# A change to a kernel

A Trainium2 kernel in Tile. Each change is traced through the code before it is run; then its result is given, and at the end why.

## The inputs

From the reference program:

~~~python
kernel_name = 'mk_adaln_ffn_d1_seqx_r4_5d9a81'
~~~

The reference program's inputs, by name, type and shape:

~~~text
x: float32 [32, 256, 256]
fside_BxSxS_0: float32 [32, 256, 256]
itok_B_18_1004: int32 [32]
L0_cond_Wq: float32 [256, 256]
L0_cond_bq: float32 [256]
L0_cond_Wk: float32 [256, 256]
L0_cond_bk: float32 [256]
L0_cond_Wv: float32 [256, 256]
L0_cond_bv: float32 [256]
L0_cond_Wo: float32 [256, 256]
L0_cond_bo: float32 [256]
L0_cond_b_prev: float32 [1, 1, 256]
L0_cond_b_self: float32 [1, 1, 256]
L0_ffn_wqkv: float32 [2, 256, 1536]
L0_ffn_q_scale: float32 [2, 64]
L0_ffn_k_scale: float32 [2, 64]
L0_ffn_wo: float32 [2, 512, 256]
L0_ffn_ln_g: float32 [2, 256]
L0_ffn_ln_b: float32 [2, 256]
L0_ffn_w1: float32 [2, 256, 1364]
L0_ffn_b1: float32 [2, 1364]
L0_ffn_w2: float32 [2, 682, 256]
L0_ffn_b2: float32 [2, 256]
~~~

## The kernel

This version passes the check below.

~~~python
from contextlib import ExitStack
import numpy as np
import concourse.bass as bass
import concourse.tile as tile
from concourse import mybir
from concourse._compat import with_exitstack
F32 = mybir.dt.float32
BF16 = mybir.dt.bfloat16
I32 = mybir.dt.int32
AF = mybir.ActivationFunctionType
ALU = mybir.AluOpType
AX = mybir.AxisListType
PSUM = bass.MemoryType.PSUM
P = 128
S = 256
D = 256
G = 2
T = G * S
NT = T // P
CH, CD = 16, 16
FH, FD = 8, 64
INNER = FH * FD
HID = int(D * 4 * 2 / 3)
NJ = (HID + P - 1) // P
DEPTH = 2
WINDOW = 128
QK_SCALE = 8.0
BIG = 2.0**100
C_ID = 0
C_MASK = C_ID + P
C_IOTA = C_MASK + 3 * P
C_SEL = C_IOTA + S
C_ONE = C_SEL + 8
C_COLS = C_ONE + 2
def shape_constants():
    misc = np.zeros((P, C_COLS), np.float32)
    misc[:, C_ID : C_ID + P] = np.eye(P, dtype=np.float32)
    q, k = np.arange(P)[:, None], np.arange(P)[None, :]
    own = np.where(k > q, -BIG, 0.0)
    before = np.where(q > k, -BIG, 0.0)
    misc[:, C_MASK : C_MASK + 3 * P] = np.concatenate([own, before, own], 1)
    misc[:, C_IOTA : C_IOTA + S] = np.arange(S, dtype=np.float32)
    p = np.arange(P)
    misc[:, C_ONE] = np.where(p % 32 == CD, 1.0, 0.0)
    misc[:, C_ONE + 1] = np.where(p % 32 == CD + 1, 1.0, 0.0)
    for i in range(8):
        misc[CD * i : CD * i + CD, C_SEL + i] = 1.0
    half = np.arange(0, FD, 2, dtype=np.float32)
    inv = (1.0 / np.float32(10000.0) ** (half / np.float32(FD))).astype(np.float32)
    t = np.arange(S, dtype=np.float32)
    freqs = t[:, None] * inv[None, :]
    freqs = np.concatenate([freqs, freqs], 1)
    base = ((half + np.float32(0.4 * FD)) / np.float32(1.4 * FD)).astype(np.float32)
    power = (t - S // 2) / np.float32(WINDOW // 2)
    scale = base[None, :] ** power[:, None]
    scale = np.concatenate([scale, scale], 1)
    cos, sin = np.cos(freqs), np.sin(freqs)
    sin = np.concatenate([-sin[:, : FD // 2], sin[:, FD // 2 :]], 1)
    rope = np.stack(
        [cos * scale * QK_SCALE, sin * scale * QK_SCALE, cos / scale, sin / scale], 1
    )
    return misc, np.ascontiguousarray(rope.astype(np.float32))
@with_exitstack
def tile_kernel(ctx: ExitStack, tc: tile.TileContext, a: dict, out: bass.AP):
    nc = tc.nc
    x, f = a["x"], a["fside_BxSxS_0"]
    B = x.shape[0]
    NG = B // G
    const = ctx.enter_context(tc.tile_pool(name="const", bufs=1))
    w2k = ctx.enter_context(tc.tile_pool(name="w2k", bufs=12))
    w15 = ctx.enter_context(tc.tile_pool(name="w15", bufs=8))
    w4k = ctx.enter_context(tc.tile_pool(name="w4k", bufs=11))
    w8k = ctx.enter_context(tc.tile_pool(name="w8k", bufs=1))
    small = ctx.enter_context(tc.tile_pool(name="small", bufs=4))
    ps = ctx.enter_context(tc.tile_pool(name="ps", bufs=1, space=PSUM))
    banks = {"sc": 4, "mm": 3, "av": 1}
    ncol = iter(range(1 << 30))
    def sb2(shape):
        return w2k.tile(shape, F32, tag="t2", name=f"t2_{next(ncol)}")
    def sb15():
        return w15.tile([P, 3, P], F32, tag="e3", name=f"e3_{next(ncol)}")
    def sb4(shape):
        return w4k.tile(shape, F32, tag="t4", name=f"t4_{next(ncol)}")
    def sb8(shape):
        return w8k.tile(shape, F32, tag="t8", name=f"t8_{next(ncol)}")
    def sm(shape, tag, bufs=4):
        return small.tile(shape, F32, tag=tag, name=f"{tag}_{next(ncol)}", bufs=bufs)
    def bank(tag, shape=(P, 512)):
        return ps.tile(
            list(shape), F32, tag=tag, name=f"{tag}_{next(ncol)}", bufs=banks[tag]
        )
    turn = iter(range(1 << 30))
    def evacuate(dst, src):
        if next(turn) % 2:
            nc.vector.tensor_copy(dst, src)
        else:
            nc.scalar.copy(dst, src)
    def ld(dst, src):
        nc.sync.dma_start(out=dst, in_=src)
    def load_sequence(n):
        t = [sb2([P, 2, D]) for _ in range(2)]
        for dst, src in zip(t, (f, x)):
            ld(dst, src[n].rearrange("(t p) d -> p t d", p=P))
        return t
    misc = const.tile([P, C_COLS], F32, name="misc")
    ld(misc, a["c_misc"])
    loaded = {0: load_sequence(0)}
    ident = misc[:, C_ID : C_ID + P]
    mask = misc[:, C_MASK : C_MASK + 3 * P]
    sel = misc[:, C_SEL : C_SEL + 8]
    mean_w = const.tile([P, P], F32, name="mean_w")
    nc.vector.memset(mean_w, 1.0 / D)
    minus_half = const.tile([P, 2 * FH], F32, name="minus_half")
    nc.vector.memset(minus_half, -0.5)
    wq = const.tile([P, 2, D], F32, name="wq")
    ld(wq, a["L0_cond_Wq"].rearrange("(c p) e -> p c e", p=P))
    wk = const.tile([P, 2, D], F32, name="wk")
    ld(wk, a["L0_cond_Wk"].rearrange("(c p) e -> p c e", p=P))
    wv = const.tile([P, 2, D], F32, name="wv")
    ld(wv, a["L0_cond_Wv"].rearrange("(c p) e -> p c e", p=P))
    wo = const.tile([P, 2, D], F32, name="wo")
    ld(wo, a["L0_cond_Wo"].rearrange("(c p) e -> p c e", p=P))
    bv = const.tile([P, D], F32, name="bv")
    ld(bv, a["L0_cond_bv"].partition_broadcast(P))
    lens_i = const.tile([B, 1], I32, name="lens_i")
    ld(lens_i, a["itok_B_18_1004"].rearrange("(b c) -> b c", c=1))
    lens = const.tile([B, 1], F32, name="lens")
    nc.vector.tensor_copy(lens, lens_i)
    iota = sb2([B, S])
    ld(iota, a["c_misc"][0:B, C_IOTA : C_IOTA + S])
    behind = const.tile([B, S], F32, name="behind")
    nc.vector.tensor_scalar(behind, iota, lens, -BIG, ALU.is_ge, ALU.mult)
    with nc.allow_non_contiguous_dma(reason="vectors, once"):
        def column(src, name, cols):
            t = const.tile([P, cols], F32, name=name)
            ld(t, src.rearrange("(c p) -> p c", p=P))
            return t
        bo = column(a["L0_cond_bo"], "bo", 2)
        b_prev = column(a["L0_cond_b_prev"].rearrange("a b d -> (a b d)"), "b_prev", 2)
        b_self = column(a["L0_cond_b_self"].rearrange("a b d -> (a b d)"), "b_self", 2)
        bq = column(a["L0_cond_bq"], "bq", 2)
        bk = column(a["L0_cond_bk"], "bk", 2)
        lg, lb, b2, b1 = [], [], [], []
        full = HID // P
        for l in range(DEPTH):
            lg.append(column(a["L0_ffn_ln_g"][l], f"lg{l}", 2))
            lb.append(column(a["L0_ffn_ln_b"][l], f"lb{l}", 2))
            b2.append(column(a["L0_ffn_b2"][l], f"b2{l}", 2))
            t = const.tile([P, 2, NJ], F32, name=f"b1{l}")
            nc.vector.memset(t, 0.0)
            for i in range(2):
                v = a["L0_ffn_b1"][l, i * HID : (i + 1) * HID]
                ld(t[:, i, 0:full], v[0 : full * P].rearrange("(c p) -> p c", p=P))
                if HID > full * P:
                    ld(
                        t[0 : HID - full * P, i, full : full + 1],
                        v[full * P : HID].rearrange("(p c) -> p c", c=1),
                    )
            b1.append(t)
    pb = bank("mm")
    for n, (w, b) in enumerate(((wq, b_self), (wk, b_self), (wk, b_prev))):
        for j in range(2):
            for c in range(2):
                nc.tensor.matmul(
                    pb[:, 2 * n + j : 2 * n + j + 1],
                    lhsT=w[:, c, j * P : (j + 1) * P],
                    rhs=b[:, c : c + 1],
                    start=(c == 0),
                    stop=(c == 1),
                )
    bias_q = const.tile([P, 2], F32, name="bias_q")
    nc.vector.tensor_tensor(bias_q, pb[:, 0:2], bq, ALU.add)
    bias_ks = const.tile([P, 2], F32, name="bias_ks")
    nc.vector.tensor_tensor(bias_ks, pb[:, 2:4], bk, ALU.add)
    bias_kp = const.tile([P, 2], F32, name="bias_kp")
    nc.vector.tensor_tensor(bias_kp, pb[:, 4:6], bk, ALU.add)
    qh = const.tile([P, G, 4, S], F32, name="qh")
    kh = const.tile([P, G, 4, S], F32, name="kh")
    vh = const.tile([P, G, 2, CH, 32], F32, name="vh")
    for t, col in ((qh, 0), (kh, 1)):
        nc.gpsimd.tensor_copy(
            t.rearrange("p b g t -> p (b g t)"),
            misc[:, C_ONE + col : C_ONE + col + 1].to_broadcast([P, 4 * T]),
        )
    nc.gpsimd.memset(vh, 0.0)
    nc.gpsimd.memset(vh[:, :, :, :, CD : CD + 1], 1.0)
    rope0 = sb2([P, 2, 4, FD])
    ld(rope0, a["c_rope"].rearrange("(t p) j d -> p t j d", p=P))
    wqkv, wout, w1, w2, rope = [], [], [], [], []
    for l in range(DEPTH):
        t = const.tile([P, 2, 3 * INNER], F32, name=f"wqkv{l}")
        ld(t, a["L0_ffn_wqkv"][l].rearrange("(c p) e -> p c e", p=P))
        wqkv.append(t)
        t = const.tile([P, INNER // P, D], F32, name=f"wout{l}")
        ld(t, a["L0_ffn_wo"][l].rearrange("(c p) e -> p c e", p=P))
        wout.append(t)
        t = const.tile([P, 2, 2 * HID], F32, name=f"w1{l}")
        ld(t, a["L0_ffn_w1"][l].rearrange("(c p) e -> p c e", p=P))
        w1.append(t)
        t = const.tile([P, NJ, D], F32, name=f"w2{l}")
        ld(t[:, 0:full, :], a["L0_ffn_w2"][l, 0 : full * P].rearrange("(c p) e -> p c e", p=P))
        if HID > full * P:
            ld(t[0 : HID - full * P, full, :], a["L0_ffn_w2"][l, full * P : HID])
        w2.append(t)
        r = const.tile([P, 2, 4, FD], F32, name=f"rope{l + 1}")
        h = FD // 2
        for n, name in enumerate(("q_scale", "k_scale")):
            sc = small.tile([P, FD], F32, tag="qks", name=f"{name}{l}", bufs=2)
            ld(sc, a[f"L0_ffn_{name}"][l].partition_broadcast(P))
            for t in range(2):
                nc.vector.tensor_tensor(
                    r[:, t, 2 * n, :], rope0[:, t, 2 * n, :], sc, ALU.mult
                )
                for to, of in ((slice(0, h), slice(h, FD)), (slice(h, FD), slice(0, h))):
                    nc.vector.tensor_tensor(
                        r[:, t, 2 * n + 1, to], rope0[:, t, 2 * n + 1, to], sc[:, of], ALU.mult
                    )
        rope.append(r)
        pb = bank("mm", (P, 2, NJ))
        for i in range(2):
            for j in range(NJ):
                m = min(P, HID - j * P)
                e0 = i * HID + j * P
                for c in range(2):
                    nc.tensor.matmul(
                        pb[:m, i, j : j + 1],
                        lhsT=w1[l][:, c, e0 : e0 + m],
                        rhs=lb[l][:, c : c + 1],
                        start=(c == 0),
                        stop=(c == 1),
                    )
        for j0, j1 in ((0, full), (full, NJ)):
            m = min(P, HID - j0 * P)
            part = b1[l][:m, :, j0:j1]
            nc.vector.tensor_tensor(part, part, pb[:m, :, j0:j1], ALU.add)
    stream = [const.tile([P, 2, G, S + 1], F32, name=f"stream{i}") for i in range(2)]
    for t in stream:
        nc.vector.memset(t[:, :, :, 0:1], 0.0)
    THIN, DENSE = 0, 1
    def projected(w, j, src):
        pm = bank("mm", (P, S))
        for c in range(2):
            nc.tensor.matmul(
                pm,
                lhsT=w[:, c, j * P : (j + 1) * P],
                rhs=src[:, c, :],
                start=(c == 0),
                stop=(c == 1),
            )
        return pm
    def turned_tiles(src):
        dst = sb2([P, 2, S])
        pt = bank("sc", (P, 2, S))
        for c in range(2):
            for t in range(2):
                nc.tensor.transpose(
                    pt[:, c, t * P : (t + 1) * P], src[:, t, c * P : (c + 1) * P], ident
                )
        evacuate(dst, pt)
        return dst
    def prepared(p, b, kept):
        n = G * p + b
        ft, xt = loaded.pop(n)
        if n + 1 < B:
            loaded[n + 1] = load_sequence(n + 1)
        for i in range(4):
            r = 32 * i + CD
            ld(
                kh[r : r + 1, b, :, :],
                behind[n : n + 1, :].unsqueeze(1).to_broadcast([1, 4, S]),
            )
        yield THIN, 0.65
        fT = turned_tiles(ft)
        yield THIN, 0.65
        xT = turned_tiles(xt)
        qc, kc, prod = sb2([P, 2, S]), sb2([P, 2, S]), sb2([P, 2, S])
        def spread(dst, src):
            for m in range(8):
                r = 32 * (m % 4)
                ld(dst[r : r + CD, b, m // 4 :: 2, :], src[CD * m : CD * m + CD, :, :])
        for j in range(2):
            yield DENSE, 0.86
            pm = projected(wq, j, fT)
            nc.scalar.activation(qc[:, j, :], pm, AF.Identity, bias=bias_q[:, j : j + 1])
        spread(qh, qc)
        for j in range(2):
            yield DENSE, 0.86
            pm = projected(wk, j, xT)
            nc.scalar.activation(kc[:, j, :], pm, AF.Identity, bias=bias_kp[:, j : j + 1])
        spread(kh, kc)
        for j in range(2):
            yield DENSE, 0.86
            pm = projected(wk, j, fT)
            nc.vector.scalar_tensor_tensor(
                prod[:, j, :], pm, bias_ks[:, j : j + 1], qc[:, j, :], ALU.add, ALU.mult
            )
        vs = sb2([P, 2, D])
        for t in range(2):
            yield DENSE, 1.72
            pm = bank("mm")
            for i, src in enumerate((xT, fT)):
                for c in range(2):
                    nc.tensor.matmul(
                        pm[:, i * D : (i + 1) * D],
                        lhsT=src[:, c, t * P : (t + 1) * P],
                        rhs=wv[:, c, :],
                        start=(c == 0),
                        stop=(c == 1),
                    )
            nc.vector.tensor_tensor(
                vh[:, b, t, :, 0:CD],
                pm[:, 0:D].rearrange("p (h d) -> p h d", h=CH),
                bv.rearrange("p (h d) -> p h d", h=CH),
                ALU.add,
            )
            nc.vector.tensor_tensor(vs[:, t, :], pm[:, D : 2 * D], bv, ALU.add)
        yield THIN, 1.2
        pf = bank("mm", (P, 2, CH))
        for t in range(2):
            for j in range(2):
                nc.tensor.matmul(
                    pf[:, t, 8 * j : 8 * j + 8],
                    lhsT=prod[:, j, t * P : (t + 1) * P],
                    rhs=sel,
                    start=True,
                    stop=True,
                )
        nself = sm([P, 2, CH], "nself", 2)
        nc.vector.tensor_scalar(nself, pf, -0.25, None, ALU.mult)
        kept[b] = vs, nself
    def attended(p, b, kept, res):
        vs, nself = kept.pop(b)
        mx = sm([P, 2, CH], "mx", 2)
        for h0 in range(0, CH, 2):
            yield THIN, 0.45
            sc = [bank("sc", (P, 2, S)) for _ in range(2)]
            for t in range(2):
                for n in range(2):
                    g, r = (h0 + n) // 4, 32 * ((h0 + n) % 4)
                    nc.tensor.matmul(
                        sc[n][:, t, :],
                        lhsT=qh[r : r + CD + 1, b, g, t * P : (t + 1) * P],
                        rhs=kh[r : r + CD + 1, b, g, :],
                        start=True,
                        stop=True,
                    )
            for n in range(2):
                nc.vector.tensor_reduce(mx[:, :, h0 + n], sc[n], AX.X, ALU.max)
        nm = sm([P, 2, CH], "nm", 2)
        nc.vector.scalar_tensor_tensor(nm, mx, -0.25, nself, ALU.mult, ALU.min)
        es = sm([P, 2, CH], "es", 2)
        nc.gpsimd.tensor_tensor(es, nm, nself, ALU.subtract)
        nc.scalar.activation(es, es, AF.Exp)
        yield THIN, 0.4
        pt = bank("sc", (P, 2, P))
        for t in range(2):
            nc.tensor.transpose(pt[0:CH, t, :], nm[:, t, :], ident)
        rows = sm([CH, S], "rows", 1)
        nc.scalar.activation(
            rows, pt[0:CH].rearrange("h t q -> h (t q)"), AF.Copy, scale=4.0
        )
        for i in range(4):
            r = 32 * i + CD + 1
            ld(qh[r : r + 1, b, :, :], rows[i::4, :])
        oh = sb4([P, 4, S])
        def weights(g):
            eT = []
            for h0 in range(0, 4, 2):
                sc = [bank("sc", (P, 2, S)) for _ in range(2)]
                for k in range(2):
                    for n in range(2):
                        r = 32 * (h0 + n)
                        nc.tensor.matmul(
                            sc[n][:, k, :],
                            lhsT=kh[r : r + CD + 2, b, g, k * P : (k + 1) * P],
                            rhs=qh[r : r + CD + 2, b, g, :],
                            start=True,
                            stop=True,
                        )
                for n in range(2):
                    e = sb2([P, 2, S])
                    nc.scalar.activation(e, sc[n], AF.Exp, scale=0.25)
                    eT.append(e)
            return eT
        def weighed(g, eT):
            acc = bank("av", (P, S))
            for k in range(2):
                for i in range(4):
                    nc.tensor.matmul(
                        acc[32 * i : 32 * i + 32, :],
                        lhsT=vh[:, b, k, 4 * g + i, :],
                        rhs=eT[i][:, k, :],
                        start=(k == 0),
                        stop=(k == 1),
                    )
            evacuate(oh[:, g, :], acc)
        eT = {}
        for g in range(5):
            if g < 4:
                yield THIN, 0.9
                eT[g] = weights(g)
            if g:
                yield THIN, 0.9
                weighed(g - 1, eT.pop(g - 1))
        at = sb2([P, 2, D])
        for t in range(2):
            yield THIN, 0.65
            pt = bank("sc", (P, 4, P))
            for g in range(4):
                nc.tensor.transpose(pt[:, g, :], oh[:, g, t * P : (t + 1) * P], ident)
            o = pt.rearrange("p g (i r) -> p (g i) r", r=32)
            den = sm([P, CH], "den")
            nc.vector.tensor_tensor(den, o[:, :, CD], es[:, t, :], ALU.add)
            nc.vector.reciprocal(den, den)
            tv = sb2([P, CH, CD])
            nc.gpsimd.tensor_tensor(
                tv,
                vs[:, t, :].rearrange("p (h d) -> p h d", h=CH),
                es[:, t, :].unsqueeze(2).to_broadcast([P, CH, CD]),
                ALU.mult,
            )
            nc.vector.tensor_tensor(tv, tv, o[:, :, 0:CD], ALU.add)
            nc.gpsimd.tensor_tensor(
                at[:, t, :].rearrange("p (h d) -> p h d", h=CH),
                tv,
                den.unsqueeze(2).to_broadcast([P, CH, CD]),
                ALU.mult,
            )
        yield THIN, 0.65
        aT = turned_tiles(at)
        for e in range(2):
            yield DENSE, 0.86
            pm = projected(wo, e, aT)
            nc.scalar.activation(
                res[:, e, b, 1:], pm, AF.Identity, bias=bo[:, e : e + 1]
            )
    def attention(l, res):
        def shifted(c, t):
            b, w = divmod(t, 2)
            return res[:, c, b, 1 - c + w * P : 1 - c + (w + 1) * P]
        v, qT, kT, raws = {}, {}, {}, {}
        def projections(t):
            b, w = divmod(t, 2)
            if w == 0:
                v[b], qT[b], kT[b] = sb4([P, 2, FH, FD]), sb4([P, 4, S]), sb4([P, 4, S])
            raws[t] = raw = sb4([P, 2, FH, FD])
            ss = sm([P, 2, FH], "ss")
            for j in range(3):
                yield DENSE, 1.72
                pm = bank("mm", (P, FH, FD))
                for c in range(2):
                    nc.tensor.matmul(
                        pm,
                        lhsT=shifted(c, t),
                        rhs=wqkv[l][:, c, j * INNER : (j + 1) * INNER],
                        start=(c == 0),
                        stop=(c == 1),
                    )
                if j == 2:
                    nc.scalar.copy(v[b][:, w], pm)
                    continue
                sq = sb2([P, FH, FD])
                nc.scalar.activation(sq, pm, AF.Square)
                nc.vector.tensor_reduce(ss[:, j, :], sq, AX.X, ALU.add)
                h = FD // 2
                cos, sin = rope[l][:, w, 2 * j, :], rope[l][:, w, 2 * j + 1, :]
                nc.vector.tensor_tensor(
                    raw[:, j], pm, cos.unsqueeze(1).to_broadcast([P, FH, FD]), ALU.mult
                )
                rot = sb2([P, FH, FD])
                for to, of in ((slice(0, h), slice(h, FD)), (slice(h, FD), slice(0, h))):
                    nc.vector.tensor_tensor(
                        rot[:, :, to],
                        pm[:, :, of],
                        sin[:, to].unsqueeze(1).to_broadcast([P, FH, h]),
                        ALU.mult,
                    )
                nc.gpsimd.tensor_tensor(raw[:, j], raw[:, j], rot, ALU.add)
            nc.vector.tensor_scalar(ss, ss, 1e-24, None, ALU.max)
            nc.gpsimd.tensor_tensor(
                ss.rearrange("p j h -> p (j h)"),
                ss.rearrange("p j h -> p (j h)"),
                minus_half,
                ALU.pow,
            )
            for j in range(2):
                nc.gpsimd.tensor_tensor(
                    raw[:, j],
                    raw[:, j],
                    ss[:, j, :].unsqueeze(2).to_broadcast([P, FH, FD]),
                    ALU.mult,
                )
        def turns(t):
            b, w = divmod(t, 2)
            raw = raws.pop(t)
            for j, dst in ((0, qT[b]), (1, kT[b])):
                yield THIN, 0.65
                pt = bank("sc", (P, 4, P))
                flat = raw[:, j].rearrange("p h d -> p (h d)")
                for c in range(4):
                    nc.tensor.transpose(pt[:, c, :], flat[:, c * P : (c + 1) * P], ident)
                evacuate(dst[:, :, w * P : (w + 1) * P], pt)
        oT = sb8([P, 4, T])
        def scores(item):
            b, c = item
            sc = [bank("sc", (P, 3 * P)) for _ in range(2)]
            for w in range(2):
                for i in range(2):
                    r = FD * i
                    nc.tensor.matmul(
                        sc[i][:, w * P : (2 * w + 1) * P],
                        lhsT=qT[b][r : r + FD, c, w * P : (w + 1) * P],
                        rhs=kT[b][r : r + FD, c, 0 : (w + 1) * P],
                        start=True,
                        stop=True,
                    )
            nm = sm([P, 2, 2], "nmf")
            den = sm([P, 2, 2], "denf")
            es = []
            for i in range(2):
                e = sb15()
                for w in range(2):
                    flat = e[:, w : 2 * w + 1, :].rearrange("p k q -> p (k q)")
                    nc.vector.tensor_tensor_reduce(
                        out=flat,
                        in0=sc[i][:, w * P : (2 * w + 1) * P],
                        in1=mask[:, w * P : (2 * w + 1) * P],
                        scale=-1.0,
                        scalar=3.0e38,
                        op0=ALU.add,
                        op1=ALU.min,
                        accum_out=nm[:, i, w : w + 1],
                    )
                for w in range(2):
                    flat = e[:, w : 2 * w + 1, :].rearrange("p k q -> p (k q)")
                    nc.scalar.activation(
                        flat,
                        flat,
                        AF.Exp,
                        bias=nm[:, i, w : w + 1],
                        scale=-1.0,
                        accum_out=den[:, i, w : w + 1],
                    )
                es.append(e)
            nc.vector.reciprocal(den, den)
            for i in range(2):
                for w in range(2):
                    flat = es[i][:, w : 2 * w + 1, :].rearrange("p k q -> p (k q)")
                    nc.vector.tensor_scalar(flat, flat, den[:, i, w : w + 1], None, ALU.mult)
            return es
        def turned(es):
            eTs = []
            for e in es:
                pt = bank("sc", (P, 3, P))
                for k in range(3):
                    nc.tensor.transpose(pt[:, k, :], e[:, k, :], ident)
                eT = sb15()
                evacuate(eT, pt)
                eTs.append(eT)
            return eTs
        def weighed(item, eTs):
            b, c = item
            acc = bank("av", (P, S))
            for k, w, tile_, start in (
                (slice(0, 2), slice(0, S), 0, True),
                (slice(2, 3), slice(P, S), 1, False),
            ):
                for i in range(2):
                    r = FD * i
                    nc.tensor.matmul(
                        acc[r : r + FD, w],
                        lhsT=v[b][:, tile_, 2 * c + i, :],
                        rhs=eTs[i][:, k, :].rearrange("p k q -> p (k q)"),
                        start=start,
                        stop=not start,
                    )
            evacuate(oT[:, c, b * S : (b + 1) * S], acc)
        for t in range(3):
            yield from projections(t)
        yield from turns(0)
        yield from turns(1)
        yield from projections(3)
        items = [(b, c) for b in range(G) for c in range(4)]
        es, eTs = {}, {}
        for s in range(len(items) + 2):
            if s < len(items):
                if s == 4:
                    yield from turns(2)
                    yield from turns(3)
                yield THIN, 0.65
                es[s] = scores(items[s])
            if 0 <= s - 1 < len(items):
                yield THIN, 1.0
                eTs[s - 1] = turned(es.pop(s - 1))
            if 0 <= s - 2 < len(items):
                yield THIN, 0.65
                weighed(items[s - 2], eTs.pop(s - 2))
        for e in range(2):
            yield DENSE, 3.44
            pm = bank("mm", (P, G, S))
            for c in range(4):
                nc.tensor.matmul(
                    pm.rearrange("p b s -> p (b s)"),
                    lhsT=wout[l][:, c, e * P : (e + 1) * P],
                    rhs=oT[:, c, :],
                    start=(c == 0),
                    stop=(c == 3),
                )
            nc.vector.tensor_tensor(res[:, e, :, 1:], res[:, e, :, 1:], pm, ALU.add)
    def feedforward(l, res):
        shifted = [res[:, c, :, 1 - c : 1 - c + S] for c in range(2)]
        yield DENSE, 1.72
        pm = bank("mm", (P, G, S))
        for c in range(2):
            nc.tensor.matmul(pm, lhsT=mean_w, rhs=shifted[c], start=(c == 0), stop=(c == 1))
        cen, sq = sb4([P, 2, T]), sb4([P, 2, T])
        for c in range(2):
            nc.vector.tensor_tensor(
                cen[:, c, :].rearrange("p (b s) -> p b s", b=G), shifted[c], pm, ALU.subtract
            )
            nc.scalar.activation(sq[:, c], cen[:, c], AF.Square)
        yield THIN, 2.3
        pv = bank("mm", (P, NT))
        for t in range(NT):
            for c in range(2):
                nc.tensor.matmul(
                    pv[:, t : t + 1],
                    lhsT=sq[:, c, t * P : (t + 1) * P],
                    rhs=mean_w[:, 0:1],
                    start=(c == 0),
                    stop=(c == 1),
                )
        rstd = sm([P, NT], "rstd", 2)
        nc.vector.tensor_scalar(rstd, pv, 1e-5, None, ALU.add)
        nc.gpsimd.tensor_tensor(rstd, rstd, minus_half[:, 0:NT], ALU.pow)
        yield THIN, 0.65
        pr = bank("mm")
        for t in range(NT):
            nc.tensor.transpose(
                pr[:, t * P : (t + 1) * P], rstd[:, t : t + 1].to_broadcast([P, P]), ident
            )
        hl = sb4([P, 2, T])
        for c in range(2):
            nc.vector.scalar_tensor_tensor(
                hl[:, c, :], cen[:, c, :], lg[l][:, c : c + 1], pr, ALU.mult, ALU.mult
            )
        def half(i, j):
            m = min(P, HID - j * P)
            pm = bank("mm")
            for c in range(2):
                e0 = i * HID + j * P
                nc.tensor.matmul(
                    pm[:m, :],
                    lhsT=w1[l][:, c, e0 : e0 + m],
                    rhs=hl[:, c, :],
                    start=(c == 0),
                    stop=(c == 1),
                )
            return m, pm
        run = NJ // 2
        for j0 in range(0, NJ, run):
            acts = []
            for j in range(j0, j0 + run):
                yield DENSE, 1.72
                m, pm = half(1, j)
                act = sb2([P, T])
                nc.scalar.activation(
                    act[:m, :], pm[:m, :], AF.Gelu, bias=b1[l][:m, 1, j : j + 1]
                )
                acts.append(act)
            for j in range(j0, j0 + run):
                yield DENSE, 1.72
                m, pm = half(0, j)
                act = acts[j - j0]
                nc.vector.scalar_tensor_tensor(
                    act[:m, :], pm[:m, :], b1[l][:m, 0, j : j + 1], act[:m, :], ALU.add, ALU.mult
                )
            for e in range(2):
                yield DENSE, 2.58
                y = bank("mm", (P, G, S))
                for j in range(j0, j0 + run):
                    m = min(P, HID - j * P)
                    nc.tensor.matmul(
                        y.rearrange("p b s -> p (b s)"),
                        lhsT=w2[l][:m, j, e * P : (e + 1) * P],
                        rhs=acts[j - j0][:m, :],
                        start=(j == j0),
                        stop=(j == j0 + run - 1),
                    )
                part = res[:, e, :, 1:]
                if j0:
                    nc.vector.tensor_tensor(part, part, y, ALU.add)
                else:
                    nc.vector.scalar_tensor_tensor(
                        part, y, b2[l][:, e : e + 1], part, ALU.add, ALU.add
                    )
    def finish(p, res):
        for b in range(G):
            n = G * p + b
            ot = sb2([P, 2, D])
            ld(ot, x[n].rearrange("(t p) d -> p t d", p=P))
            yield THIN, 0.65
            pt = bank("sc", (P, 2, D))
            for w in range(2):
                for c in range(2):
                    nc.tensor.transpose(
                        pt[:, w, c * P : (c + 1) * P],
                        res[:, c, b, 1 + w * P : 1 + (w + 1) * P],
                        ident,
                    )
            nc.vector.tensor_tensor(ot, ot, pt, ALU.add)
            nc.scalar.dma_start(out=out[n].rearrange("(t p) d -> p t d", p=P), in_=ot)
    def group(p):
        res = stream[p % 2]
        kept = {}
        for b in range(G):
            yield from prepared(p, b, kept)
        for b in range(G):
            yield from attended(p, b, kept, res)
        for l in range(DEPTH):
            yield from attention(l, res)
            yield from feedforward(l, res)
        yield from finish(p, res)
    HALF, SLACK, SHARE, MEMORY = 108.0, 8.0, 0.5, 3.0
    active = []
    started, filled = 0, SHARE
    while started < NG or active:
        if started < NG and len(active) < 2 and (not active or active[0][2] >= HALF * started):
            gen = group(started)
            active.append([gen, next(gen), HALF * started])
            started += 1
        pick = min(active, key=lambda g: g[2])
        if len(active) == 2:
            other = active[1 - active.index(pick)]
            want = DENSE if filled < SHARE else THIN
            if other[2] - pick[2] < SLACK and pick[1][0] != want and other[1][0] == want:
                pick = other
        kind, cost = pick[1]
        keep = MEMORY / (MEMORY + cost)
        filled = keep * filled + (1 - keep) * kind
        pick[2] += cost
        pick[1] = next(pick[0], None)
        if pick[1] is None:
            active.remove(pick)
_INS = [
    "x", "fside_BxSxS_0", "itok_B_18_1004",
    "L0_cond_Wq", "L0_cond_bq", "L0_cond_Wk", "L0_cond_bk", "L0_cond_Wv", "L0_cond_bv",
    "L0_cond_Wo", "L0_cond_bo", "L0_cond_b_prev", "L0_cond_b_self",
    "L0_ffn_wqkv", "L0_ffn_q_scale", "L0_ffn_k_scale", "L0_ffn_wo", "L0_ffn_ln_g", "L0_ffn_ln_b",
    "L0_ffn_w1", "L0_ffn_b1", "L0_ffn_w2", "L0_ffn_b2",
]
def kernel(**inputs):
    import concourse.bacc as _bacc
    from concourse.bass_utils import run_bass_kernel_spmd as _run
    nc = _bacc.Bacc("TRN2", target_bir_lowering=False, num_devices=1)
    given = {name: np.ascontiguousarray(inputs[name]) for name in _INS}
    given["c_misc"], given["c_rope"] = shape_constants()
    arrays, args = {}, {}
    for name, v in given.items():
        arrays[f"in_{name}_dram"] = v
        args[name] = nc.dram_tensor(
            f"in_{name}_dram", v.shape, mybir.dt.from_np(v.dtype), kind="ExternalInput"
        ).ap()
    out = nc.dram_tensor("out_0_dram", given["x"].shape, F32, kind="ExternalOutput").ap()
    with tile.TileContext(nc) as tc:
        tile_kernel(tc, args, out)
    r = _run(nc, [arrays], core_ids=[0])
    return r.results[0]["out_0_dram"]
~~~

## The check

Each version is built for the chip and then run in the instruction-level simulator with its race detector on. The run must end, and the outputs must be finite and agree with the reference within bounds. A version can fail by a data race, a semaphore race, a deadlock, NaN or inf, wrong values, a read of memory that it has not written, or a refusal by the build. The simulator fills memory that was never written with NaN and refuses most reads of bytes that still belong to an earlier tile. Tile gives a tile its slot at its first write; tiles of one tag take their slots in the order in which the code first writes them, while other ready work may be reordered; a deadlock over slots is found when the kernel is built.

## Change 1, to the kernel above

~~~diff
--- before.py
+++ after.py
@@ -1,4 +1,5 @@
 from contextlib import ExitStack
+from itertools import chain
 import numpy as np
 import concourse.bass as bass
 import concourse.tile as tile
@@ -69,8 +70,7 @@
     const = ctx.enter_context(tc.tile_pool(name="const", bufs=1))
     w2k = ctx.enter_context(tc.tile_pool(name="w2k", bufs=12))
     w15 = ctx.enter_context(tc.tile_pool(name="w15", bufs=8))
-    w4k = ctx.enter_context(tc.tile_pool(name="w4k", bufs=11))
-    w8k = ctx.enter_context(tc.tile_pool(name="w8k", bufs=1))
+    w4k = ctx.enter_context(tc.tile_pool(name="w4k", bufs=13))
     small = ctx.enter_context(tc.tile_pool(name="small", bufs=4))
     ps = ctx.enter_context(tc.tile_pool(name="ps", bufs=1, space=PSUM))
     banks = {"sc": 4, "mm": 3, "av": 1}
@@ -81,8 +81,6 @@
         return w15.tile([P, 3, P], F32, tag="e3", name=f"e3_{next(ncol)}")
     def sb4(shape):
         return w4k.tile(shape, F32, tag="t4", name=f"t4_{next(ncol)}")
-    def sb8(shape):
-        return w8k.tile(shape, F32, tag="t8", name=f"t8_{next(ncol)}")
     def sm(shape, tag, bufs=4):
         return small.tile(shape, F32, tag=tag, name=f"{tag}_{next(ncol)}", bufs=bufs)
     def bank(tag, shape=(P, 512)):
@@ -104,7 +102,7 @@
         return t
     misc = const.tile([P, C_COLS], F32, name="misc")
     ld(misc, a["c_misc"])
-    loaded = {0: load_sequence(0)}
+    loaded = {n: load_sequence(n) for n in range(G)}
     ident = misc[:, C_ID : C_ID + P]
     mask = misc[:, C_MASK : C_MASK + 3 * P]
     sel = misc[:, C_SEL : C_SEL + 8]
@@ -261,17 +259,15 @@
     def prepared(p, b, kept):
         n = G * p + b
         ft, xt = loaded.pop(n)
-        if n + 1 < B:
-            loaded[n + 1] = load_sequence(n + 1)
         for i in range(4):
             r = 32 * i + CD
             ld(
                 kh[r : r + 1, b, :, :],
                 behind[n : n + 1, :].unsqueeze(1).to_broadcast([1, 4, S]),
             )
-        yield THIN, 0.65
+        yield THIN, 0.5, 0.0
         fT = turned_tiles(ft)
-        yield THIN, 0.65
+        yield THIN, 0.5, 0.0
         xT = turned_tiles(xt)
         qc, kc, prod = sb2([P, 2, S]), sb2([P, 2, S]), sb2([P, 2, S])
         def spread(dst, src):
@@ -279,24 +275,24 @@
                 r = 32 * (m % 4)
                 ld(dst[r : r + CD, b, m // 4 :: 2, :], src[CD * m : CD * m + CD, :, :])
         for j in range(2):
-            yield DENSE, 0.86
+            yield DENSE, 0.86, 0.0
             pm = projected(wq, j, fT)
             nc.scalar.activation(qc[:, j, :], pm, AF.Identity, bias=bias_q[:, j : j + 1])
         spread(qh, qc)
         for j in range(2):
-            yield DENSE, 0.86
+            yield DENSE, 0.86, 0.0
             pm = projected(wk, j, xT)
             nc.scalar.activation(kc[:, j, :], pm, AF.Identity, bias=bias_kp[:, j : j + 1])
         spread(kh, kc)
         for j in range(2):
-            yield DENSE, 0.86
+            yield DENSE, 0.86, 0.0
             pm = projected(wk, j, fT)
             nc.vector.scalar_tensor_tensor(
                 prod[:, j, :], pm, bias_ks[:, j : j + 1], qc[:, j, :], ALU.add, ALU.mult
             )
         vs = sb2([P, 2, D])
         for t in range(2):
-            yield DENSE, 1.72
+            yield DENSE, 1.72, 0.0
             pm = bank("mm")
             for i, src in enumerate((xT, fT)):
                 for c in range(2):
@@ -314,7 +310,7 @@
                 ALU.add,
             )
             nc.vector.tensor_tensor(vs[:, t, :], pm[:, D : 2 * D], bv, ALU.add)
-        yield THIN, 1.2
+        yield THIN, 0.8, 0.0
         pf = bank("mm", (P, 2, CH))
         for t in range(2):
             for j in range(2):
@@ -328,30 +324,30 @@
         nself = sm([P, 2, CH], "nself", 2)
         nc.vector.tensor_scalar(nself, pf, -0.25, None, ALU.mult)
         kept[b] = vs, nself
-    def attended(p, b, kept, res):
-        vs, nself = kept.pop(b)
+    def largest(b, kept):
+        vs, nself = kept[b]
         mx = sm([P, 2, CH], "mx", 2)
-        for h0 in range(0, CH, 2):
-            yield THIN, 0.45
-            sc = [bank("sc", (P, 2, S)) for _ in range(2)]
+        for g in range(4):
+            yield THIN, 1.1, 0.5
+            sc = [bank("sc", (P, 2, S)) for _ in range(4)]
             for t in range(2):
-                for n in range(2):
-                    g, r = (h0 + n) // 4, 32 * ((h0 + n) % 4)
-                    nc.tensor.matmul(
-                        sc[n][:, t, :],
+                for i in range(4):
+                    r = 32 * i
+                    nc.tensor.matmul(
+                        sc[i][:, t, :],
                         lhsT=qh[r : r + CD + 1, b, g, t * P : (t + 1) * P],
                         rhs=kh[r : r + CD + 1, b, g, :],
                         start=True,
                         stop=True,
                     )
-            for n in range(2):
-                nc.vector.tensor_reduce(mx[:, :, h0 + n], sc[n], AX.X, ALU.max)
+            for i in range(4):
+                nc.vector.tensor_reduce(mx[:, :, 4 * g + i], sc[i], AX.X, ALU.max)
         nm = sm([P, 2, CH], "nm", 2)
         nc.vector.scalar_tensor_tensor(nm, mx, -0.25, nself, ALU.mult, ALU.min)
         es = sm([P, 2, CH], "es", 2)
         nc.gpsimd.tensor_tensor(es, nm, nself, ALU.subtract)
         nc.scalar.activation(es, es, AF.Exp)
-        yield THIN, 0.4
+        yield THIN, 0.4, 3.0
         pt = bank("sc", (P, 2, P))
         for t in range(2):
             nc.tensor.transpose(pt[0:CH, t, :], nm[:, t, :], ident)
@@ -362,25 +358,26 @@
         for i in range(4):
             r = 32 * i + CD + 1
             ld(qh[r : r + 1, b, :, :], rows[i::4, :])
+        kept[b] = vs, es
+    def attended(b, kept):
         oh = sb4([P, 4, S])
         def weights(g):
+            sc = [bank("sc", (P, 2, S)) for _ in range(4)]
+            for k in range(2):
+                for i in range(4):
+                    r = 32 * i
+                    nc.tensor.matmul(
+                        sc[i][:, k, :],
+                        lhsT=kh[r : r + CD + 2, b, g, k * P : (k + 1) * P],
+                        rhs=qh[r : r + CD + 2, b, g, :],
+                        start=True,
+                        stop=True,
+                    )
             eT = []
-            for h0 in range(0, 4, 2):
-                sc = [bank("sc", (P, 2, S)) for _ in range(2)]
-                for k in range(2):
-                    for n in range(2):
-                        r = 32 * (h0 + n)
-                        nc.tensor.matmul(
-                            sc[n][:, k, :],
-                            lhsT=kh[r : r + CD + 2, b, g, k * P : (k + 1) * P],
-                            rhs=qh[r : r + CD + 2, b, g, :],
-                            start=True,
-                            stop=True,
-                        )
-                for n in range(2):
-                    e = sb2([P, 2, S])
-                    nc.scalar.activation(e, sc[n], AF.Exp, scale=0.25)
-                    eT.append(e)
+            for i in range(4):
+                e = sb2([P, 2, S])
+                nc.scalar.activation(e, sc[i], AF.Exp, scale=0.25)
+                eT.append(e)
             return eT
         def weighed(g, eT):
             acc = bank("av", (P, S))
@@ -397,14 +394,15 @@
         eT = {}
         for g in range(5):
             if g < 4:
-                yield THIN, 0.9
+                yield THIN, 1.1, 0.5
                 eT[g] = weights(g)
             if g:
-                yield THIN, 0.9
+                yield THIN, 1.1, 0.5 if g < 4 else 2.5
                 weighed(g - 1, eT.pop(g - 1))
-        at = sb2([P, 2, D])
+        vs, es = kept[b]
+        kept[b] = at = sb2([P, 2, D])
         for t in range(2):
-            yield THIN, 0.65
+            yield THIN, 0.5, 1.0
             pt = bank("sc", (P, 4, P))
             for g in range(4):
                 nc.tensor.transpose(pt[:, g, :], oh[:, g, t * P : (t + 1) * P], ident)
@@ -426,15 +424,16 @@
                 den.unsqueeze(2).to_broadcast([P, CH, CD]),
                 ALU.mult,
             )
-        yield THIN, 0.65
-        aT = turned_tiles(at)
+    def conditioned(b, kept, res):
+        yield THIN, 0.5, 5.0
+        aT = turned_tiles(kept.pop(b))
         for e in range(2):
-            yield DENSE, 0.86
+            yield DENSE, 0.86, 0.0 if e else 1.5
             pm = projected(wo, e, aT)
             nc.scalar.activation(
                 res[:, e, b, 1:], pm, AF.Identity, bias=bo[:, e : e + 1]
             )
-    def attention(l, res):
+    def attention(l, res, ahead):
         def shifted(c, t):
             b, w = divmod(t, 2)
             return res[:, c, b, 1 - c + w * P : 1 - c + (w + 1) * P]
@@ -446,7 +445,7 @@
             raws[t] = raw = sb4([P, 2, FH, FD])
             ss = sm([P, 2, FH], "ss")
             for j in range(3):
-                yield DENSE, 1.72
+                yield DENSE, 1.72, 0.5
                 pm = bank("mm", (P, FH, FD))
                 for c in range(2):
                     nc.tensor.matmul(
@@ -494,13 +493,13 @@
             b, w = divmod(t, 2)
             raw = raws.pop(t)
             for j, dst in ((0, qT[b]), (1, kT[b])):
-                yield THIN, 0.65
+                yield THIN, 0.5, 1.0
                 pt = bank("sc", (P, 4, P))
                 flat = raw[:, j].rearrange("p h d -> p (h d)")
                 for c in range(4):
                     nc.tensor.transpose(pt[:, c, :], flat[:, c * P : (c + 1) * P], ident)
                 evacuate(dst[:, :, w * P : (w + 1) * P], pt)
-        oT = sb8([P, 4, T])
+        oT = {}
         def scores(item):
             b, c = item
             sc = [bank("sc", (P, 3 * P)) for _ in range(2)]
@@ -574,8 +573,22 @@
                         start=start,
                         stop=not start,
                     )
-            evacuate(oT[:, c, b * S : (b + 1) * S], acc)
-        for t in range(3):
+            evacuate(oT[b][:, c, :], acc)
+        def summed(b):
+            pm = bank("mm", (P, 2, S))
+            for e in range(2):
+                for c in range(4):
+                    nc.tensor.matmul(
+                        pm[:, e, :],
+                        lhsT=wout[l][:, c, e * P : (e + 1) * P],
+                        rhs=oT[b][:, c, :],
+                        start=(c == 0),
+                        stop=(c == 3),
+                    )
+            nc.vector.tensor_tensor(res[:, :, b, 1:], res[:, :, b, 1:], pm, ALU.add)
+        yield from projections(0)
+        yield from ahead
+        for t in range(1, 3):
             yield from projections(t)
         yield from turns(0)
         yield from turns(1)
@@ -584,32 +597,26 @@
         es, eTs = {}, {}
         for s in range(len(items) + 2):
             if s < len(items):
+                b, c = items[s]
+                if c == 0:
+                    oT[b] = sb4([P, 4, S])
                 if s == 4:
                     yield from turns(2)
                     yield from turns(3)
-                yield THIN, 0.65
+                yield THIN, 0.8, 0.5
                 es[s] = scores(items[s])
             if 0 <= s - 1 < len(items):
-                yield THIN, 1.0
+                yield THIN, 0.75, 0.5 if s < len(items) else 3.0
                 eTs[s - 1] = turned(es.pop(s - 1))
             if 0 <= s - 2 < len(items):
-                yield THIN, 0.65
+                yield THIN, 0.8, 0.3 if s <= len(items) else 1.2
                 weighed(items[s - 2], eTs.pop(s - 2))
-        for e in range(2):
-            yield DENSE, 3.44
-            pm = bank("mm", (P, G, S))
-            for c in range(4):
-                nc.tensor.matmul(
-                    pm.rearrange("p b s -> p (b s)"),
-                    lhsT=wout[l][:, c, e * P : (e + 1) * P],
-                    rhs=oT[:, c, :],
-                    start=(c == 0),
-                    stop=(c == 3),
-                )
-            nc.vector.tensor_tensor(res[:, e, :, 1:], res[:, e, :, 1:], pm, ALU.add)
+            if s in (6, len(items) + 1):
+                yield DENSE, 3.44, 0.3 if s == 6 else 1.0
+                summed(0 if s == 6 else 1)
     def feedforward(l, res):
         shifted = [res[:, c, :, 1 - c : 1 - c + S] for c in range(2)]
-        yield DENSE, 1.72
+        yield DENSE, 1.72, 1.5
         pm = bank("mm", (P, G, S))
         for c in range(2):
             nc.tensor.matmul(pm, lhsT=mean_w, rhs=shifted[c], start=(c == 0), stop=(c == 1))
@@ -619,7 +626,7 @@
                 cen[:, c, :].rearrange("p (b s) -> p b s", b=G), shifted[c], pm, ALU.subtract
             )
             nc.scalar.activation(sq[:, c], cen[:, c], AF.Square)
-        yield THIN, 2.3
+        yield THIN, 2.0, 3.5
         pv = bank("mm", (P, NT))
         for t in range(NT):
             for c in range(2):
@@ -633,7 +640,7 @@
         rstd = sm([P, NT], "rstd", 2)
         nc.vector.tensor_scalar(rstd, pv, 1e-5, None, ALU.add)
         nc.gpsimd.tensor_tensor(rstd, rstd, minus_half[:, 0:NT], ALU.pow)
-        yield THIN, 0.65
+        yield THIN, 0.5, 3.5
         pr = bank("mm")
         for t in range(NT):
             nc.tensor.transpose(
@@ -661,7 +668,7 @@
         for j0 in range(0, NJ, run):
             acts = []
             for j in range(j0, j0 + run):
-                yield DENSE, 1.72
+                yield DENSE, 1.72, 0.0 if j else 2.5
                 m, pm = half(1, j)
                 act = sb2([P, T])
                 nc.scalar.activation(
@@ -669,14 +676,14 @@
                 )
                 acts.append(act)
             for j in range(j0, j0 + run):
-                yield DENSE, 1.72
+                yield DENSE, 1.72, 0.0
                 m, pm = half(0, j)
                 act = acts[j - j0]
                 nc.vector.scalar_tensor_tensor(
                     act[:m, :], pm[:m, :], b1[l][:m, 0, j : j + 1], act[:m, :], ALU.add, ALU.mult
                 )
             for e in range(2):
-                yield DENSE, 2.58
+                yield DENSE, 2.58, 0.0 if e else 1.5
                 y = bank("mm", (P, G, S))
                 for j in range(j0, j0 + run):
                     m = min(P, HID - j * P)
@@ -699,7 +706,7 @@
             n = G * p + b
             ot = sb2([P, 2, D])
             ld(ot, x[n].rearrange("(t p) d -> p t d", p=P))
-            yield THIN, 0.65
+            yield THIN, 0.5, 1.0
             pt = bank("sc", (P, 2, D))
             for w in range(2):
                 for c in range(2):
@@ -710,38 +717,70 @@
                     )
             nc.vector.tensor_tensor(ot, ot, pt, ALU.add)
             nc.scalar.dma_start(out=out[n].rearrange("(t p) d -> p t d", p=P), in_=ot)
-    def group(p):
+    kept, read = [{} for _ in range(NG)], [set() for _ in range(NG)]
+    def prepare(p):
+        for b in range(G):
+            assert p == 0 or b in read[p - 1]
+            yield from prepared(p, b, kept[p])
+    def front(p):
         res = stream[p % 2]
-        kept = {}
         for b in range(G):
-            yield from prepared(p, b, kept)
+            yield from largest(b, kept[p])
         for b in range(G):
-            yield from attended(p, b, kept, res)
-        for l in range(DEPTH):
-            yield from attention(l, res)
-            yield from feedforward(l, res)
+            yield from attended(b, kept[p])
+            read[p].add(b)
+            if b == 0:
+                first = conditioned(0, kept[p], res)
+        yield from first
+        last = conditioned(1, kept[p], res)
+        yield from attention(0, res, last if p else chain(last, prepare(1)) if NG > 1 else last)
+    def back(p):
+        res = stream[p % 2]
+        yield from feedforward(0, res)
+        yield from attention(1, res, ())
+        for n in range(G * (p + 2), min(G * (p + 3), B)):
+            loaded[n] = load_sequence(n)
+        yield from feedforward(1, res)
         yield from finish(p, res)
-    HALF, SLACK, SHARE, MEMORY = 108.0, 8.0, 0.5, 3.0
-    active = []
-    started, filled = 0, SHARE
-    while started < NG or active:
-        if started < NG and len(active) < 2 and (not active or active[0][2] >= HALF * started):
-            gen = group(started)
-            active.append([gen, next(gen), HALF * started])
-            started += 1
-        pick = min(active, key=lambda g: g[2])
-        if len(active) == 2:
-            other = active[1 - active.index(pick)]
-            want = DENSE if filled < SHARE else THIN
-            if other[2] - pick[2] < SLACK and pick[1][0] != want and other[1][0] == want:
-                pick = other
-        kind, cost = pick[1]
-        keep = MEMORY / (MEMORY + cost)
-        filled = keep * filled + (1 - keep) * kind
-        pick[2] += cost
-        pick[1] = next(pick[0], None)
-        if pick[1] is None:
-            active.remove(pick)
+        if p + 2 < NG:
+            yield from prepare(p + 2)
+    FRONT, BACK, LEAD, SHARE, MEMORY = 85.0, 142.0, 0.08, 0.5, 3.0
+    state = {"now": 0.0, "filled": SHARE}
+    def woven(*lanes):
+        active = []
+        for gen, time in lanes:
+            unit = next(gen, None)
+            if unit:
+                active.append({"gen": gen, "time": time, "used": 0.0, "unit": unit, "free": state["now"] + unit[2]})
+        while active:
+            now = state["now"]
+            ready = [g for g in active if g["free"] <= now] or [min(active, key=lambda g: g["free"])]
+            pick = min(ready, key=lambda g: g["used"] / g["time"])
+            want = DENSE if state["filled"] < SHARE else THIN
+            for other in ready:
+                ahead = other["used"] / other["time"] - pick["used"] / pick["time"]
+                if pick["unit"][0] != want and other["unit"][0] == want and ahead < LEAD:
+                    pick = other
+            kind, cost, _ = pick["unit"]
+            keep = MEMORY / (MEMORY + cost)
+            state["filled"] = keep * state["filled"] + (1 - keep) * kind
+            state["now"] = max(now, pick["free"]) + cost
+            pick["used"] += cost
+            pick["unit"] = next(pick["gen"], None)
+            if pick["unit"] is None:
+                active.remove(pick)
+            else:
+                pick["free"] = state["now"] + pick["unit"][2]
+    woven((prepare(0), 1.0))
+    for n in range(G, min(2 * G, B)):
+        loaded[n] = load_sequence(n)
+    for p in range(NG + 1):
+        lanes = []
+        if p < NG:
+            lanes.append((front(p), FRONT))
+        if p:
+            lanes.append((back(p - 1), BACK))
+        woven(*lanes)
 _INS = [
     "x", "fside_BxSxS_0", "itok_B_18_1004",
     "L0_cond_Wq", "L0_cond_bq", "L0_cond_Wk", "L0_cond_bk", "L0_cond_Wv", "L0_cond_bv",
~~~

### Trace

1. Hunks in order.
 - `chain` import.
 - `w4k` goes from 11 to 13 slots; `w8k` and `sb8` go.
 - `loaded` starts with both sequences of group 0 (four `t2` tiles); `prepared` no longer loads ahead.
 - Every `yield` gains a third value, a delay.
 - `attended` is split into `largest`, `attended` and `conditioned`, with four `sc` banks per head group.
 - `attention` takes `ahead`. `oT` becomes two `t4` tiles, and the output projection becomes `summed(b)` on one `mm` bank.
 - `group` and its loop become `prepare`, `front`, `back` and `woven`.

2. Space. A `t4` tile is at most `[P, 4, S]` F32 = 4 KiB per partition, so two more slots cost 8 KiB. The removed `[P, 4, T]` tile was 8 KiB. The sum is unchanged. PSUM is still 4 + 3 + 1 = 8 banks.

3. Does each generator yield three values, as `unit[2]` and `kind, cost, _ = pick["unit"]` need? The yields of `prepared`, `largest`, `attended`, `conditioned`, `projections`, `turns`, the item loop, `feedforward` and `finish` are all rewritten. `yield THIN, 1.1, 0.5 if g < 4 else 2.5` parses as a triple. `ahead=()` yields nothing, which is legal.

4. Who fills `kept` before it is read?
 - Group 0: `woven((prepare(0), 1.0))` runs to its end, so `kept[0][0]` and `kept[0][1]` hold `(vs, nself)` before `largest`.
 - `largest` replaces each with `(vs, es)`. `attended` reads that and stores `at`.
 - `conditioned` pops after its first yield. `first` is only consumed after both `attended` calls, so the value is `at`.
 - Group 1 is prepared inside `front(0)` by `chain(last, prepare(1))`. Group p+1 is prepared at the end of `back(p - 1)`, in the round of `front(p)`. Each exists before its `front`.

5. Can `assert p == 0 or b in read[p - 1]` fire? Costs for `front`: `largest` 9.6, `attended` 19.6, so both sets of reads end near 29.2 of 85, ratio 0.34. Costs for `back`: feedforward 35.2, attention 50.3, feedforward 35.2, finish 1.0, so `prepare` begins near 121.7 of 142, ratio 0.86. `pick` takes the least ratio among ready lanes, and the lead is otherwise limited to `LEAD` 0.08. Delays let the other lane run on for a few units, far short of 0.5. In `front(0)` both entries exist already. The assert holds, and writes to `qh`, `kh` and `vh` for the next group come after all readers in code order, so Tile orders them.

6. Is the residual read before it is written? `projections(0)` has b = 0, w = 0 and reads only `res[:, c, 0, ...]`, written by `first`. `last` writes b = 1 within `ahead`, before t = 2 needs b = 1. Column 0 is zeroed once. `stream[p % 2]` was last used by `back(p - 2)`, whose round ended earlier.

7. `oT` and `summed`. `oT[0]` is made at s = 0, `oT[1]` at s = 4. At s = 2 `weighed` does item 0; at s = 5 item 3; at s = 6 item 4, then `summed(0)`, whose four chunks are present. At s = 9 item 7 is weighed, then `summed(1)`. All projections of this layer precede s = 0 in code order, so changing `res` at s = 6 disturbs none of them.

8. PSUM flags in `summed`. `pm` is 2 × 256 F32 = one bank. The e = 0 chain ends before e = 1 issues `start`. The Trainium skill's PSUM page says the flag clears bits over the bank, not data, so e = 0's sums survive. Reading them on VectorE with one PSUM input is legal. Fine.

9. Four row tiles at once. `r = 32 * i` sends four row groups to `sc[0]`..`sc[3]`, four separate banks. The PSUM page forbids different row tiles in one bank at once; each bank here sees one `r`, and reuse follows a VectorE or ScalarE reader. Head `4 * g + i` equals the old `h0 + n`. Operands have 17 or 18 rows starting at 0, 32, 64, 96, inside one row group each. `mx` is fully written over g = 0..3.

10. `t2`, 12 slots: can it lock? In `front(0)`: `vs` ×2 and four loaded tiles make 6; `weights(0)` makes 10; `weights(1)` wants 4 more and gets 2. The holders from g = 0 leave through `weighed(0)`, which needs `vh`, four written `eT` and the `av` bank, none of them waiting on g = 1's tiles. Its matmuls may be reordered ahead of the waiting exponentials, so the slots return. In `attended(1)` the fixed holders are `vs1`, `at0` and four loads, again 6. Middle trips g = 2, 3 repeat this.

11. A harder cycle: `weights(g + 1)` holds all four `sc` banks awaiting `t2`, while the other lane's `turned` wants `sc` to release `av`. That needs none of the four exponentials to get a slot. `front(0)` has no other lane. For p ≥ 1 the loads occur after back's attention (ratio 0.60), past `attended`; fixed holders are two, plus four `eT`, leaving six less `acts` (three) or `sq`/`rot`. At least three `sc` banks return, and the cycle does not form. `prepared` peaks at eight `t2` tiles.

12. `t4`, 13 slots, with two attentions overlapping. Slots count from first write: `qT` and `kT` at `turns`, `oT` at `weighed`. Back's attention peaks at 7 (`v` ×2, `qT`, `kT`, two `raw`, `oT[0]`) near ratio 0.44 to 0.47. Front then holds about 3 (`raw` ×2, `v`), or 5 if 0.08 ahead: 12 at most. Later, back holds 4 against front's 5 to 7. Against feedforward, 7 + 3 = 10. Even 7 + 7 would release through back's `scores` of earlier items without a new `t4` tile.

13. `e3`, 8 slots: one lane can use 8 transiently in `turned`. Front reaches items at about 56.3/85 = 0.66, when back's items (0.41 to 0.60) are done or draining with 4 or fewer. `nself`, `nm` and `es` have two buffers, `rows` one; each next use follows the last reader in code order, since `es` for group p + 1 is made in `front(p + 1)`.

14. Last rounds: `p + 2 < NG` guards `prepare`, the load ranges become empty, and p = NG runs `back(NG - 1)` alone. With NG = 1, `last` alone is used.

15. Weighing. No fault is found. The riskiest new access is the slot demand of `attended` with four loads live; it closes at `weighed(g - 1, eT.pop(g - 1))`, which frees tiles without needing later ones. What remains is a lane timing that overlaps more than estimated in steps 11 to 13. A pass is expected.

Verdict before the run: it passes the check (chance of passing: 88 in 100).

### Result

The version passed the check. It also gave the right result on a Trainium2 chip.

## Why change 1 passed

A near version produced NaN or inf:

~~~text
NonfiniteError: dt.float32@sc_122_750_set:[[512, 128], [1, 512]]_acted has 45 nonfinite elements, 0.06866455078125%
~~~

From that version to this one:

~~~diff
--- before.py
+++ after.py
@@ -1,3 +1,4 @@
 from contextlib import ExitStack
+from itertools import chain
 import numpy as np
 import concourse.bass as bass
@@ -717,7 +718,8 @@
             nc.vector.tensor_tensor(ot, ot, pt, ALU.add)
             nc.scalar.dma_start(out=out[n].rearrange("(t p) d -> p t d", p=P), in_=ot)
-    kept = [{} for _ in range(NG)]
+    kept, read = [{} for _ in range(NG)], [set() for _ in range(NG)]
     def prepare(p):
         for b in range(G):
+            assert p == 0 or b in read[p - 1]
             yield from prepared(p, b, kept[p])
     def front(p):
@@ -727,8 +729,10 @@
         for b in range(G):
             yield from attended(b, kept[p])
+            read[p].add(b)
             if b == 0:
                 first = conditioned(0, kept[p], res)
         yield from first
-        yield from attention(0, res, conditioned(1, kept[p], res))
+        last = conditioned(1, kept[p], res)
+        yield from attention(0, res, last if p else chain(last, prepare(1)) if NG > 1 else last)
     def back(p):
         res = stream[p % 2]
@@ -777,6 +781,4 @@
         if p:
             lanes.append((back(p - 1), BACK))
-        elif NG > 1:
-            lanes.append((prepare(1), FRONT / 4))
         woven(*lanes)
 _INS = [
~~~

The riskiest place is `qh`, `kh` and `vh`. They are single `const` tiles indexed by `b`, not by group, so preparing group 1 overwrites the q, k and v of group 0. Tile orders conflicting accesses as the code writes them, so an early overwrite is no race: the later reads simply get the next group's data. The code must therefore emit the preparation of entry b of group p + 1 after the `attended` call for b of group p; this version emits all of it after both calls.

For group 1, `chain(last, prepare(1))` does this, as it is consumed inside `attention(0, ...)`, after the `attended` loop. For later groups `prepare(p + 2)` ends `back(p)`, and `assert p == 0 or b in read[p - 1]` would stop the build if it came early.

The near version had `lanes.append((prepare(1), FRONT / 4))` beside `front(0)` and no assert. Its `kh` mask-row loads for b = 0 run before its first yield, ahead of any score matmul of `largest`. By the printed costs and delays, its `spread` calls for b = 0 fall inside the `largest` of b = 0, and those for b = 1 before the last unit of the `largest` of b = 1, so all of them precede the first `attended`. The maximum in `rows` and the scores in `weights` then come from different groups, so `AF.Exp` likely overflows. The message names `_acted` with an `sc` bank of 128 × 512, and 45 of 65,536 is the printed share. It does not say which activation; the Exp in `weights` is likely. The deciding rule comes from the code.

The trace in hindsight. The forecast was right. Step 5 decided it: it put both `attended` calls at 29.2 of 85 and `prepare` at 121.7 of 142, and closed the rewriting of `qh`, `kh` and `vh` by code order. Those numbers recount. The near version's failure is the one that step excludes.

Step 12 is false at "Later, back holds 4". After `turns(3)`, when both `raw` tiles are read, and through s = 5 it is five (`v` ×2, `qT[1]`, `kT[1]`, `oT[0]`), and five again at s = 6 until `summed(0)`. Five against seven is 12 of 13 slots, so the conclusion stands.

Steps 11 to 13 rested on estimated lane timing. The pass settles that no slot deadlock occurs in this build.

To carry over. When a change interleaves the preparation of the next group with the current one over single-buffered tiles, check that the code emits every read of the current group before the first overwriting write, including loads issued before a generator's first yield. Tile keeps the order the code gives to conflicting accesses, even when that order is wrong.
